# Two-batch sixteen-head attention followed by a top-1 routed expert layer

A Trainium2 kernel in raw Bass, and a series of changes to it. Each change is traced through the code, then its result is given.

The kernel runs attention for two batches of 512 tokens, sixteen heads in four groups, and then sends each token to one of eight experts with 128 slots each. The PE computes scores into the four `SC` banks from high and low halves of queries and keys, DVE takes maxima, ACT takes exponentials, and transposed probabilities come from the PE through `TP` or from DVE block transposes. The stages named `after(b, k)` form the output projection, router logits, slots and dispatch inputs. Those of the first batch are threaded through the second batch's units, except DVE's `after(0, 11)`, which runs in the tail with those of the second. `STAGE_BANK` names the PSUM bank of each stage, and counted semaphores alone order the engines over banks and buffers.

## The inputs

The reference program's inputs, by name, type and shape:

~~~text
x: float32 [2, 512, 128]
cond_8: float32 [2, 8]
L0_cond_W_up: float32 [8, 256, 128]
L0_cond_b_up: float32 [8, 256]
L0_cond_W_gate: float32 [8, 256, 128]
L0_cond_b_gate: float32 [8, 256]
L0_cond_W_down: float32 [8, 128, 256]
L0_cond_b_down: float32 [8, 128]
L0_attn_Wq: float32 [128, 128]
L0_attn_bq: float32 [128]
L0_attn_Wk: float32 [128, 128]
L0_attn_bk: float32 [128]
L0_attn_Wv: float32 [128, 128]
L0_attn_bv: float32 [128]
L0_attn_Wo: float32 [128, 128]
L0_attn_bo: float32 [128]
L0_attn_conv_w: float32 [16, 16, 3]
L0_attn_conv_b: float32 [16]
L0_cond2_W_base: float32 [128, 128]
L0_cond2_b_base: float32 [128]
L0_cond2_As: float32 [8, 16, 128]
L0_cond2_Bs: float32 [8, 128, 16]
L0_ffn_wg: float32 [128, 8]
L0_ffn_w1: float32 [8, 128, 512]
L0_ffn_b1: float32 [8, 512]
L0_ffn_w2: float32 [8, 512, 128]
L0_ffn_b2: float32 [8, 128]
~~~

## The kernel

This version passes the check below. Parts that the changes do not touch are left out, as marked.

~~~python
import numpy as np
import concourse.bass as bass
from concourse import mybir
from contextlib import ExitStack
B, S, C = 2, 512, 128
H, DH, TAPS = 16, 8, 3
E, HE, HID = 8, 256, 512
T = B * S
NT = T // 128
QT = S // 128
G = 4
NG = H // G
U = G * QT
RING = 8
AHEAD = 4
TURN = 10
AT_PE = {(0, 10): 0, (0, 12): 3, (0, 14): 2, (1, 1): 6, (1, 3): 1, (1, 6): 7, (NG - 1, 10): 4, (NG - 1, 13): 5}
AT_ACT = {(0, 11): 0, (0, 14): 3, (0, 15): 2, (1, 7): 7, (NG - 1, 11): 4, (NG - 1, 14): 5}
AT_DVE = {(0, 13): 3, (1, 2): 6, (1, 4): 1, (1, 5): 7, (1, 6): 13, (1, 9): 8, (NG - 1, 10): 9, (NG - 1, 12): 10,
          (NG - 1, 14): 5}
CAP = T // E
VW = 32
NJ = HID // 128
BQ, BK, BO, BB, CW = 0, 1, 2, 3, 4
CB = CW + H * TAPS
B1 = CB + H
WG = B1 + E * NJ
LW = WG + E
BV = LW + B
NCOLS = BV + C
WU, EB = 0, HE
WGT = EB + 5
WD = WGT + HE
EW = WD + 2 * C
ID, TRI, IO8, IP, IOTA = 0, 128, 256, 264, 272
NCONST = IOTA + E * CAP
def build(nc, cond, wexp, xT, wqkvo, lora, cols, b2row, w1, w2, consts, out, swap):
    f32, f32r = mybir.dt.float32, mybir.dt.float32r
    u32 = mybir.dt.uint32
    ALU, ACT, AX = mybir.AluOpType, mybir.ActivationFunctionType, mybir.AxisListType
    with ExitStack() as ctx:
        def sb(name, shape, dt=f32):
            return ctx.enter_context(nc.sbuf_tensor(name, shape, dt))
        def sem(name):
            return ctx.enter_context(nc.semaphore(name))
        banks = [ctx.enter_context(nc.psum_tensor(n, [128, 512], f32))
                 for n in ("sc0", "sc1", "sc2", "sc3", "tp0", "tp1", "pvbank", "misc")]
        SC, TP, PV, MISC = banks[0:4], banks[4:6], banks[6], banks[7]
        FRONT = [banks[0:4], banks[4:8]]
# ... lines 50 to 73 left out
        RAW = sb("RAW", [128, S])
# ... lines 75 to 78 left out
        V = sb("V", [128, B, QT, H, DH])
# ... lines 80 to 91 left out
        PT = sb("PT", [128, 16 * S])
        rec = sb("rec", [128, QT, 2, G // 2])
        O = sb("O", [128, QT, C])
        OT = sb("OT", [128, S])
        q32 = [RAW, OT]
        x1T, zT = yT[:, 0, :], yT[:, 1, :]
        X1 = sb("X1", [128, NT, C])
        Zh = sb("Zh", [128, NT, C], f32r)
        Zl = sb("Zl", [128, NT, C], f32r)
        lg = sb("lg", [128, QT, E])
        es = sb("es", [128, QT, E])
# ... lines 103 to 108 left out
        SR = sb("SR", [128, T])
        D = sb("D", [128, NT, T], f32r)
        EOh, EOl = Zh, Zl
        flat = PT[:, :]
        half, cross_words = 8 * S, 4 * QT * 96
        PTA = flat[:, 0:half].rearrange("p (g k c) -> p g k c", g=G, k=QT)
        PTB = flat[:, half:half + 2 * cross_words].rearrange("p (w i k c) -> p w i k c", w=2, k=QT, i=4)
        PTC = flat[:, half + 2 * cross_words:16 * S].rearrange("p (w k c) -> p w k c", w=2, k=QT)
        staging = w2s[:, :, :, :].rearrange("p e j c -> p (e j c)")
        TB = staging[:, 0:2 * cross_words].rearrange("p (w i k c) -> p w i k c", w=2, k=QT, i=4)
        PTX = staging[:, cross_words:cross_words + 2048].rearrange("p (h k c) -> p h k c", h=2, k=QT)
        Ub = [[flat[:, (4 * b + i) * 512:(4 * b + i + 1) * 512] for i in range(2)] for b in range(B)]
        Tb = [[flat[:, (4 * b + 2 + i) * 512:(4 * b + 3 + i) * 512] for i in range(2)] for b in range(B)]
        Sb_ = [[flat[:, 4096 + (4 * b + i) * 512:4096 + (4 * b + i + 1) * 512] for i in range(2)] for b in range(B)]
        Hb = [[flat[:, 4096 + (4 * b + 2 + i) * 512:4096 + (4 * b + 3 + i) * 512] for i in range(2)] for b in range(B)]
        DT = flat[:, 0:1024]
        HT = [flat[:, 1024 + 512 * i:1536 + 512 * i].rearrange("p (j s) -> p j s", j=NJ) for i in range(2)]
        CT = flat[:, 2048:3072]
        OUT = flat[:, 3072:4096].rearrange("p (t m) -> p t m", t=NT)
        COMB = [[t[:, i, :] for t in (Qh, Ql, Kh, Kl) for i in range(2)],
                [D[:, e, 0:S] for e in range(E)]]
        EO = [ta, tc_]
        STAGE_BANK = [[MISC] * 8, [TP[0], TP[1], SC[3], TP[1], MISC, PV, MISC, SC[0]]]
        names = """spare cond cmax cidx up0 up1 down0 down1 xt0 xt1 wq lora cols b2 w1 w2 cst outd
            hb bsc ones kpad vpad wefmm wefe
            mlp ut sm hm ymm yev qmm kmm vmm qev qhi qlo kev vev
            cw ac d kc hi lo sc mx ex tp tpx eva evx tb tm0 tm1 ts0 ts1 vst pv raw
            otr rcp on o2t ote wo x1 xtr xte zmm zte ztr zhi zlo lgm nl nla nr msk cum rt wfm wft wgm wge wpm wpe
            slt wze dg srm sre disp0 dsp dtea dted onr k0 kl0 eo hmm heva hevd eom eoh eol dt2
            cmb cte ftr fo""".split()
        s = {n: sem("s_" + n) for n in names}
        block = ctx.enter_context(nc.Block())
        def last_pair(b, g, u):
            return b == B - 1 and isinstance(g, int) and g == NG - 1 and u >= U // 2
        def by_blocks(b, g, u):
            return u % 8 in (0, 2, 4) and not last_pair(b, g, u)
        def by_pe(b, g, u):
            at = u % 8
            return 10 * (NG * b + g) + 5 * (u // 8) + (at // 2 if at % 2 == 0 or at < 7 or last_pair(b, g, u) else 4)
        def nth_blocks(b, g, u):
            return 6 * (NG * b + g) + 3 * (u // 8) + u % 8 // 2
# ... lines 150 to 200 left out
            def low_half(hd, n):
                pool.wait_ge(s["cw"], hd + 2)
                pool.wait_ge(s["hi"], hd + 1)
                pool.tensor_tensor(Kl[:, n, :], kc[:, n, :], Kh[:, n, :].bitcast(f32), ALU.subtract)\
                    .then_inc(s["lo"], 1)
# ... lines 206 to 245 left out
        def _(act):
# ... lines 247 to 260 left out
            def y(b):
                act.wait_ge(s["ymm"], b + 1)
                act.activation(yT[:, b, :], FRONT[b][0][:, :], ACT.Identity, bias=we[:, b, EB + 4:EB + 5])\
                    .then_inc(s["yev"], 1)
            def keys(b):
                act.wait_ge(s["kmm"], b + 1)
                act.activation(Kp[:, b, 1:S + 1], FRONT[b][1][:, :], ACT.Identity, bias=col[:, BK:BK + 1])\
                    .then_inc(s["kev"], 1)
            def high_queries(b):
                act.wait_ge(s["qev"], b + 1)
                act.activation(Qh[:, b, :], q32[b][:, :], ACT.Copy).then_inc(s["qhi"], 1)
            def high_first(hd):
                act.wait_ge(s["kc"], hd + 1)
                act.activation(Kh[:, hd, :], kc[:, hd, :], ACT.Copy).then_inc(s["hi"], 1)
# ... lines 275 to 281 left out
            def high_half(hd, n):
                act.wait_ge(s["kc"], hd + 1)
                act.wait_ge(s["sc"], QT * (hd - 1))
                act.activation(Kh[:, n, :], kc[:, n, :], ACT.Copy).then_inc(s["hi"], 1)
            def exp(n, k):
                act.wait_ge(s["mx"], n + 2)
                act.activation(Pb[:, k, :], Pb[:, k, :], ACT.Exp, bias=nbias[:, k:k + 1], scale=-1.0)\
                    .then_inc(s["ex"], 1)
            def stage_values(b, g):
                act.wait_ge(s["pv"], 2 * (NG * b + g) + 1)
                src = V[:, b, :, bass.ds(G * g, G), :] if not isinstance(g, int) else \
                    V[:, b, :, G * g:G * g + G, :]
                act.activation(Vst[:, :, :, 0:DH], src, ACT.Copy).then_inc(s["vst"], 1)
            def after(b, k):
                tiles = slice(QT * b, QT * (b + 1))
                bank = STAGE_BANK[b][k]
                by_token = bank[:, :].rearrange("p (t m) -> p t m", t=QT)
                if k == 0:
                    act.wait_ge(s["o2t"], b + 1)
                    act.activation(OT[:, :], bank[:, :], ACT.Copy).then_inc(s["ote"], 1)
                elif k == 2:
                    act.wait_ge(s["zmm"], b + 1)
                    act.activation(zT, bank[:, :], ACT.Identity, bias=bz[:, b:b + 1]).then_inc(s["zte"], 1)
                elif k == 3:
                    act.wait_ge(s["nl"], b + 1)
                    act.activation(es[:, :, :], lg[:, :, :], ACT.Exp).then_inc(s["nla"], 1)
                elif k == 4:
                    act.wait_ge(s["xtr"], b + 1)
                    act.activation(X1[:, tiles, :], by_token, ACT.Copy).then_inc(s["xte"], 1)
                elif k == 5:
                    act.wait_ge(s["ztr"], b + 1)
                    act.activation(Zh[:, tiles, :], by_token, ACT.Copy).then_inc(s["zhi"], 1)
                elif k == 7:
                    act.wait_ge(s["srm"], b + 1)
                    act.activation(SR[:, S * b:S * (b + 1)], bank[:, :], ACT.Copy).then_inc(s["sre"], 1)
            def unit(b, g, u):
                n = U * (NG * b + g) + u
                hd = H * b + G * g + u // QT
                if b == 1 and isinstance(g, int) and (g, u) in AT_ACT:
                    after(0, AT_ACT[g, u])
                if u % 2 == 1 or u % 8 == 6 and not last_pair(b, g, u):
                    nth = by_pe(b, g, u)
                    bank = TP[1 if last_pair(b, g, u) else by_pe(0, 0, u) % 2]
                    half_tile = u % QT // 2
                    dst = PTA[:, u // QT % G, :, half_tile * 128:(half_tile + 1) * 128] if u % 2 else \
                        PTC[:, u // 8, :, :]
                    act.wait_ge(s["tp"], nth + 2)
                    act.activation(dst, bank[:, :].rearrange("p (k q) -> p k q", k=QT), ACT.Copy)\
                        .then_inc(s["eva"], 1)
                if not isinstance(g, int) or n + AHEAD < U * NG * B:
                    exp(n + AHEAD, (u + AHEAD) % RING)
                if u % QT == 3 and (not isinstance(g, int) or hd + 3 < B * H):
                    high_half(hd + 3, (u // QT + 1) % 2)
                if u == 9:
                    stage_values(b, g)
# ... lines 337 to 342 left out
                elif u == 9:
                    act.wait_ge(s["vev"], B)
                    act.wait_ge(s["vpad"], 2)
                unit(0, 0, u)
            act.wait_ge(s["ones"], 1)
            act.wait_ge(s["cst"], 16)
            act.activation(ones_r[:, :], ones[:, :], ACT.Copy).then_inc(s["onr"], 1)
            act.activation(tri_r[:, :], cst[:, TRI:TRI + 128], ACT.Copy).then_inc(s["onr"], 1)
            with act.Fori(0, NG - 1) as g:
                for u in range(TURN, U + TURN):
                    unit(0, g + u // U, u % U)
            for u in range(TURN, U):
                unit(0, NG - 1, u)
            for u in range(NG * U):
                unit(1, u // U, u % U)
            for k in (0, 2, 3, 5):
                after(1, k)
            act.wait_ge(s["dsp"], 1)
            act.activation(DT[:, 0:512], SC[0][:, :], ACT.Copy).then_inc(s["dtea"], 1)
            def hidden(e):
                act.wait_ge(s["hmm"], e + 1)
                if e >= 2:
                    act.wait_ge(s["eom"], e - 1)
                for j in range(NJ):
                    act.activation(HT[0][:, j, :], SC[2][:, j * 128:(j + 1) * 128], ACT.Relu,
                                   bias=col[:, B1 + NJ * e + j:B1 + NJ * e + j + 1]).then_inc(s["heva"], 1)
            hidden(0)
            after(1, 7)
            after(1, 4)
            for e in range(E):
                if e % 2 == 1 and e + 1 < E:
                    hidden(e + 1)
                act.wait_ge(s["eo"], e + 1)
                act.activation(EOh[:, e, :], EO[e % 2][:, 0:C], ACT.Copy).then_inc(s["eoh"], 1)
            for i in range(NT // 2):
                act.wait_ge(s["cmb"], 1 + i // 2)
                act.activation(CT[:, i * 256:(i + 1) * 256], (PV, MISC)[i // 2][:, i % 2 * 256:(i % 2 + 1) * 256],
                               ACT.Copy).then_inc(s["cte"], 1)
        @block.vector
        def _(dve):
            dve.memset(nbias[:, 0:1], 0.0)
            dve.memset(nbias[:, 1:2], 0.0).then_inc(s["raw"], 1)
            dve.memset(nbias[:, 2:3], 0.0).then_inc(s["mx"], 1)
            dve.memset(nbias[:, 3:4], 0.0).then_inc(s["on"], 1)
# ... lines 387 to 399 left out
            for b in range(B):
                dve.wait_ge(s[f"up{b}"], 16)
                dve.tensor_scalar(hb[:, b, :], we[:, b, EB:EB + 2], 0.5, None, ALU.mult).then_inc(s["hb"], 1)
                dve.wait_ge(s["wefmm"], B)
                dve.tensor_tensor(weff[:, b, :], MISC[:, b * C:(b + 1) * C], lo_w[:, 2, :], ALU.add)\
                    .then_inc(s["wefe"], 1)
            def middle_tap(hd, b, o, n):
# ... lines 407 to 425 left out
            def queries(b):
                dve.wait_ge(s["qmm"], b + 1)
                dve.tensor_scalar(q32[b][:, :], FRONT[b][2][:, :], col[:, BQ:BQ + 1], -float(DH) ** -0.5,
                                  ALU.add, ALU.mult).then_inc(s["qev"], 1)
            def low_queries(b):
                dve.wait_ge(s["qhi"], b + 1)
                dve.tensor_tensor(Ql[:, b, :], q32[b][:, :], Qh[:, b, :].bitcast(f32), ALU.subtract)\
                    .then_inc(s["qlo"], 1)
# ... lines 434 to 461 left out
            def raw_out(b, g):
                dve.wait_ge(s["pv"], 2 * (NG * b + g) + 1)
                dve.wait_ge(s["otr"], NG * b + g)
                dve.tensor_copy(RAW[:, :], PV[:, :]).then_inc(s["raw"], 1)
            def normalise(b, g):
                dve.wait_ge(s["otr"], NG * b + g + 1)
# ... lines 468 to 479 left out
            def over_experts(a):
                return a.rearrange("p (t a) -> p t a", a=1).broadcast_to([128, QT, E])
            io8 = cst[:, IO8:IO8 + E].rearrange("p (a e) -> p a e", a=1).broadcast_to([128, QT, E])
            lmax, ssum, gmax, idx, pos, s1 = (r1[:, i, :] for i in range(6))
            def after(b, k):
                tiles = slice(QT * b, QT * (b + 1))
                bank = MISC if k > 7 else STAGE_BANK[b][k]
                n = [9 * b + {6: 4, 13: 7}.get(k, 0)]
                def step(ins):
                    n[0] += 1
                    ins.then_inc(s["nr"], 1)
                    dve.wait_ge(s["nr"], n[0])
                if k == 1:
                    dve.wait_ge(s["wo"], b + 1)
                    dve.scalar_tensor_tensor(x1T, bank[:, :], col[:, BO:BO + 1], xTs[:, S * b:S * (b + 1)],
                                             ALU.add, ALU.add).then_inc(s["x1"], 1)
                elif k == 5:
                    dve.wait_ge(s["zhi"], b + 1)
                    dve.tensor_tensor(Zl[:, tiles, :], bank[:, :].rearrange("p (t m) -> p t m", t=QT),
                                      Zh[:, tiles, :].bitcast(f32), ALU.subtract).then_inc(s["zlo"], 1)
                elif k == 3:
                    L = bank[:, 0:QT * E].rearrange("p (t e) -> p t e", e=E)
                    dve.wait_ge(s["lgm"], b + 1)
                    step(dve.tensor_reduce(lmax, L, AX.X, ALU.max))
                    step(dve.tensor_tensor(eq[:, :, :], L, over_experts(lmax), ALU.is_equal))
                    step(dve.scalar_tensor_tensor(eq[:, :, :], eq[:, :, :], -float(E), io8, ALU.mult, ALU.add))
                    step(dve.tensor_reduce(idx, eq[:, :, :], AX.X, ALU.min))
                    dve.scalar_tensor_tensor(mask[:, tiles, :], io8, -float(E), over_experts(idx),
                                             ALU.add, ALU.is_equal).then_inc(s["msk"], 1)
                    dve.tensor_tensor(lg[:, :, :], L, over_experts(lmax), ALU.subtract).then_inc(s["nl"], 1)
                elif k == 6:
                    dve.wait_ge(s["cum"], b + 1)
                    cum = bank[:, 64:64 + QT * E].rearrange("p (t e) -> p t e", e=E)
                    step(dve.tensor_tensor(eq[:, :, :], cum, mask[:, tiles, :].bitcast(f32), ALU.mult))
                    step(dve.tensor_reduce(pos, eq[:, :, :], AX.X, ALU.add))
                    step(dve.scalar_tensor_tensor(s1, idx, float(CAP), pos, ALU.mult, ALU.add))
                    dve.scalar_tensor_tensor(slot[:, tiles], pos, float(CAP), s1, ALU.is_le, ALU.mult)\
                        .then_inc(s["slt"], 1)
                elif k == 13:
                    dve.wait_ge(s["nla"], b + 1)
                    step(dve.tensor_reduce(ssum, es[:, :, :], AX.X, ALU.add))
                    step(dve.reciprocal(gmax, ssum))
                    dve.scalar_tensor_tensor(gval[:, tiles], pos, float(CAP), gmax, ALU.is_le, ALU.mult)\
                        .then_inc(s["rt"], 1)
                elif k == 7:
                    dve.wait_ge(s["slt"], b + 1)
                    per_token = slot[:, tiles].rearrange("p (q a) -> p q a", a=1).broadcast_to([128, QT, 128])
                    dve.tensor_tensor(diag[:, :, :], ident.rearrange("p (a c) -> p a c", a=1)
                                      .broadcast_to([128, QT, 128]), per_token, ALU.mult).then_inc(s["dg"], 1)
                elif k in (8, 9, 10, 11):
                    t = QT * b + k - 8
                    dve.wait_ge(s["slt"], b + 1)
                    dve.tensor_scalar(D[:, t, :], cst[:, IOTA:IOTA + T], slot[:, t:t + 1], None, ALU.is_equal)\
                        .then_inc(s["disp0"], 1)
# ... lines 534 to 553 left out
            def unit(b, g, u):
                n = U * (NG * b + g) + u
                m, j = u + AHEAD, u // QT
                if not (isinstance(g, int) and b + g == 0):
                    if u == 8:
                        raw_out(b, g)
                    elif u == 9:
                        normalise(b, g)
                if b == 1 and isinstance(g, int) and (g, u) in AT_DVE:
                    after(0, AT_DVE[g, u])
                if not isinstance(g, int) or n + AHEAD < U * NG * B:
                    over = isinstance(g, int) and G * g + m // QT >= H
                    if not isinstance(g, int) or n >= 4:
                        gone = (b, g, u - 4) if u >= 4 else (b, g - 1, u + U - 4)
                        if by_blocks(*gone):
                            dve.wait_ge(s["tb"], nth_blocks(*gone) + 1)
                        elif last_pair(*gone) and u % 2 == 0:
                            dve.wait_ge(s["tpx"], (u - 4 - U // 2) // 2 + 1)
                        else:
                            dve.wait_ge(s["tp"], by_pe(*gone) + 2)
                    maximum(n + AHEAD, m % RING, G * g + m // QT - (H if over else 0))
                half_tile, w = u % QT // 2, u // (2 * QT)
                if last_pair(b, g, u) and u % 2 == 0:
                    dve.wait_ge(s["tpx"], (u - U // 2) // 2 + 1)
                    if u == U // 2:
                        dve.wait_ge(s["ts1"], 16 * (B * NG - 1))
                    dve.tensor_copy(PTX[:, j % 2, :, half_tile * 128:(half_tile + 1) * 128],
                                    TP[0][:, :].rearrange("p (k q) -> p k q", k=QT))\
                        .then_inc(s["evx"], 1)
                elif by_blocks(b, g, u):
                    if u % (2 * QT) == 0 and (not isinstance(g, int) or b + g > 0):
                        dve.wait_ge(s[f"ts{w}"], 16 * (NG * b + g))
                    dve.wait_ge(s["ex"], n + 2)
                    at = 64 * (j % 2) + 32 * half_tile
                    dve.transpose(TB[:, w, :, :, at:at + 32].rearrange("p i k c -> p k i c"),
                                  Pb[:, u % RING, :].rearrange("p (k i c) -> p k i c", i=4, c=32)).then_inc(s["tb"], 1)
                if u % QT == 2 and (not isinstance(g, int) or H * b + G * g + j + 3 < B * H):
                    over = isinstance(g, int) and G * g + j + 3 >= H
                    middle_tap(H * b + G * g + j + 3, b + 1 if over else b,
                               G * g + j + 3 - (H if over else 0), (j + 1) % 2)
# ... lines 594 to 615 left out
            def spread(e, b):
                dve.tensor_scalar(COMB[b][e], SR[:, S * b:S * (b + 1)], cst[:, IP + e:IP + e + 1],
                                  None, ALU.is_equal).then_inc(s["dt2"], 1)
            dve.wait_ge(s["pv"], 4 * NG + 1)
            dve.wait_ge(s["otr"], B * NG)
            dve.tensor_copy(RAW[:, 0:384], PV[:, 0:384]).then_inc(s["raw"], 1)
            dve.wait_ge(s["pv"], 4 * NG + 2)
            dve.tensor_copy(RAW[:, 384:512], SC[3][:, 0:128]).then_inc(s["raw"], 1)
            dve.wait_ge(s["sre"], 1)
            spread(0, 0)
            spread(1, 0)
            normalise(1, NG)
            after(0, 11)
            for e in range(2, 6):
                spread(e, 0)
            for k in (3, 6, 8, 5, 9, 10, 11):
                after(1, k)
            dve.wait_ge(s["dsp"], 2)
            dve.tensor_copy(DT[:, 512:1024], SC[1][:, :]).then_inc(s["dted"], 1)
            for k in (1, 7, 13):
                after(1, k)
            spread(6, 0)
            spread(7, 0)
            dve.wait_ge(s["b2"], 16)
            for e in range(E):
                if e % 2 == 0:
                    dve.wait_ge(s["hmm"], e + 2)
                    if e >= 2:
                        dve.wait_ge(s["eom"], e)
                    for j in range(NJ):
                        at = B1 + NJ * (e + 1) + j
                        dve.tensor_scalar(HT[1][:, j, :], SC[3][:, j * 128:(j + 1) * 128],
                                          col[:, at:at + 1], 0.0, ALU.add, ALU.max).then_inc(s["hevd"], 1)
                if e == 0:
                    dve.wait_ge(s["sre"], 2)
                spread(e, 1)
                dve.wait_ge(s["eom"], e + 1)
                if e >= 2:
                    dve.wait_ge(s["eoh"], e - 1)
                    dve.wait_ge(s["eol"], e - 1)
                dve.tensor_tensor(EO[e % 2][:, 0:C], TP[e % 2][:, 0:C], b2s[:, e * C:(e + 1) * C], ALU.add)\
                    .then_inc(s["eo"], 1)
                dve.wait_ge(s["eoh"], e + 1)
                dve.tensor_tensor(EOl[:, e, :], EO[e % 2][:, 0:C], EOh[:, e, :].bitcast(f32), ALU.subtract)\
                    .then_inc(s["eol"], 1)
            for t in range(NT):
                dve.wait_ge(s["ftr"], t // 2 + 1)
                dve.scalar_tensor_tensor(OUT[:, t, :], SC[t // 2][:, t % 2 * 128:(t % 2 + 1) * 128],
                                         gval[:, t:t + 1], X1[:, t, :], ALU.mult, ALU.add).then_inc(s["fo"], 1)
        @block.tensor
        def _(pe):
            def keep_busy(bank, n):
                for _ in range(n):
                    pe.matmul(bank[:, 0:128], ones[:, :], ones[:, :], start=True, stop=True)
            pe.wait_ge(s["ones"], 1)
            keep_busy(SC[0], 10)
            pe.wait_ge(s["lora"], 16)
            for b in range(B):
                pe.wait_ge(s["bsc"], b + 1)
                pe.matmul(MISC[:, b * C:(b + 1) * C], lo_w[:, 0, :], bs[:, b, :], start=True, stop=True)\
                    .then_inc(s["wefmm"], 1)
            for b in range(B):
                pe.wait_ge(s[f"xt{b}"], 16)
                pe.wait_ge(s[f"up{b}"], 16)
                for i in range(4):
# ... lines 681 to 685 left out
                    pe.matmul(FRONT[b][i][:, :], we[:, b, at:at + 128], xTs[:, S * b:S * (b + 1)],
                              start=True, stop=True).then_inc(s["mlp"], 1)
            pe.wait_ge(s["wq"], 16)
            def gated(b):
# ... lines 690 to 695 left out
            def project(b):
                bank = FRONT[b]
                pe.wait_ge(s["yev"], b + 1)
                pe.matmul(bank[1][:, :], wq[:, 1, :], yT[:, b, :], start=True, stop=True).then_inc(s["kmm"], 1)
                pe.matmul(bank[2][:, :], wq[:, 0, :], yT[:, b, :], start=True, stop=True).then_inc(s["qmm"], 1)
                for k in range(QT):
                    mm = pe.matmul(bank[3][:, k * 128:(k + 1) * 128], yT[:, b, k * 128:(k + 1) * 128], wq[:, 2, :],
                                   start=True, stop=True)
                mm.then_inc(s["vmm"], 1)
            gated(0)
# ... lines 706 to 708 left out
            def scores(n, hd, b, u):
# ... lines 710 to 715 left out
                pe.wait_ge(s["mx"], n - 2)
                pe.matmul(SC[k][:, :], ql, Kh[:, h2, :], start=True, stop=False)
                pe.matmul(SC[k][:, :], qh, Kl[:, h2, :], start=False, stop=False)
                pe.matmul(SC[k][:, :], qh, Kh[:, h2, :], start=False, stop=True).then_inc(s["sc"], 1)
            def outputs(pair, w, gi):
                pe.wait_ge(s["eva"], 5 * pair + 6)
# ... lines 722 to 742 left out
            def last_outputs(l):
                bank = (PV[:, 256:384], SC[3][:, 0:128])[l]
                pe.wait_ge(s["evx"], 3 + l)
                pe.wait_ge(s["eva"], 10 * B * NG - 1 + l)
                for k in range(QT):
                    for f in range(2):
                        for i in range(2):
                            at = 32 * (2 * f + i)
                            x = (PTX[:, i, k], PTA[:, 2 + i, k])[f][:, 128 * l:128 * l + 128]
                            mm = pe.matmul(bank[at:at + VW, :], Vst[:, k, 2 + i, :], x,
                                           start=(k == 0), stop=(k == QT - 1))
                mm.then_inc(s["pv"], 1)
            def turn(bank, src, name):
                for q in range(QT):
                    mm = pe.transpose(bank[:, q * 128:(q + 1) * 128], src(q), ident)
                mm.then_inc(s[name], 1)
            def by_token(b, g):
                pe.wait_ge(s["on"], 2 * (NG * b + g) - 1)
                if b and not isinstance(g, int):
                    pe.wait_ge(s["sre"], 1)
                elif b:
                    pe.wait_ge(s["sre" if g else "wze"], 1 if g else 2)
                pe.wait_ge(s["vev"], B)
                pe.wait_ge(s["raw"], NG * b + g + 1)
                turn(MISC, lambda j: RAW[:, j * 128:(j + 1) * 128], "otr")
            def project_x(b):
                if b == 0:
                    pe.wait_ge(s["ote"], b + 1)
                pe.matmul(STAGE_BANK[b][2][:, :], weff[:, b, :], xTs[:, S * b:S * (b + 1)], start=True, stop=False)
            def gate_inputs(b):
                bank = STAGE_BANK[b][3]
                if b == 0:
                    pe.wait_ge(s["on"], 2 * NG + 1)
                    pe.wait_ge(s["wge"], B + 1)
                    pe.wait_ge(s["wpe"], 1)
                pe.matmul(bank[:, 0:QT * E].rearrange("p (t e) -> p t e", e=E), ones[:, :],
                          bzg[:, b:b + 1, :].broadcast_to([128, QT, E]), start=True, stop=False)
                for q in range(QT):
                    pe.matmul(bank[:, q * E:(q + 1) * E], xTs[:, S * b + q * 128:S * b + (q + 1) * 128],
                              weffg[:, b, :], start=False, stop=False)
            def earlier_tiles(at):
                for p in range(QT):
                    pe.matmul(at, ones_r[:, :], mask[:, p:p + 1, :].broadcast_to([128, QT, E]),
                              start=(p == 0), stop=False)
            def weights(k):
                at = MISC[:, B * C + B:B * C + B + B * E].rearrange("p (b e) -> p b e", e=E)
                if k == 0:
                    pe.wait_ge(s["vev"], B)
                    for i in range(B):
                        mm = pe.transpose(MISC[:, i * C:(i + 1) * C], weff[:, i, :], ident)
                    mm.then_inc(s["wfm"], 1)
                elif k == 1:
                    pe.wait_ge(s["wft"], 1)
                    for i in range(B):
                        pe.matmul(MISC[:, i * C:(i + 1) * C], wq[:, 4, :], weff[:, i, :], start=True, stop=True)
                        pe.matmul(MISC[:, B * C + i:B * C + i + 1], weff[:, i, :], col[:, BO:BO + 1],
                                  start=True, stop=True)
                        mm = pe.matmul(at[:, i, :], weffT[:, i, :], col[:, WG:WG + E], start=True, stop=True)
                    mm.then_inc(s["wgm"], 1)
                else:
                    pe.wait_ge(s["wge"], B + 1)
                    for i in range(B):
                        mm = pe.matmul(at[:, i, :], wq[:, 4, :], weffg[:, i, :], start=True, stop=True)
                    mm.then_inc(s["wpm"], 1)
            def after(b, k):
                bank = MISC if k > 7 else STAGE_BANK[b][k]
                if k == 0:
                    pe.wait_ge(s["on"], 2 * NG * (b + 1) + 1)
                    turn(bank, lambda q: O[:, q, :], "o2t")
                elif k == 1:
                    pe.wait_ge(s["slt"] if b == 0 else s["nl"], b + 1)
                    pe.wait_ge(s["ote"], b + 1)
                    pe.matmul(bank[:, :], wq[:, 3, :], OT[:, :], start=True, stop=True).then_inc(s["wo"], 1)
                elif k == 2:
                    if b == 0:
                        pe.wait_ge(s["nl"], 1)
                        project_x(b)
                    pe.wait_ge(s["ote"], b + 1)
                    pe.wait_ge(s["wze"], 2)
                    pe.matmul(bank[:, :], wz[:, b, :], OT[:, :], start=False, stop=True).then_inc(s["zmm"], 1)
                elif k == 3:
                    pe.wait_ge(s["ote"], b + 1)
                    if b == 0:
                        gate_inputs(b)
                    for q in range(QT):
                        mm = pe.matmul(bank[:, q * E:(q + 1) * E], OT[:, q * 128:(q + 1) * 128], wzg[:, b, :],
                                       start=False, stop=(q == QT - 1))
                    mm.then_inc(s["lgm"], 1)
                elif k == 4:
                    pe.wait_ge(s["x1"], b + 1)
                    if b == 0:
                        pe.wait_ge(s["on"], 2 * (2 * NG - 1) + 1)
                    else:
                        pe.wait_ge(s["slt"], 2)
                    turn(bank, lambda q: x1T[:, q * 128:(q + 1) * 128], "xtr")
                elif k == 5:
                    if b == 0:
                        pe.wait_ge(s["xte"], 1)
                    pe.wait_ge(s["zte"], b + 1)
                    turn(bank, lambda q: zT[:, q * 128:(q + 1) * 128], "ztr")
                elif k == 6:
                    at = bank[:, 64:64 + QT * E].rearrange("p (t e) -> p t e", e=E)
                    if b == 0:
                        pe.wait_ge(s["zte"], 1)
                        pe.wait_ge(s["onr"], 2)
                    else:
                        earlier_tiles(at)
                    pe.wait_ge(s["msk"], b + 1)
                    mm = pe.matmul(at, tri_r[:, :], mask[:, QT * b:QT * (b + 1), :], start=(b == 0), stop=False)
                    for p in range(QT * b, QT * (b + 1) - 1):
                        first = p + 1 - QT * b
                        mm = pe.matmul(at[:, first:, :], ones_r[:, :],
                                       mask[:, p:p + 1, :].broadcast_to([128, QT - first, E]),
                                       start=False, stop=(p == QT * (b + 1) - 2))
                    mm.then_inc(s["cum"], 1)
                elif k == 7:
                    pe.wait_ge(s["dg"], b + 1)
                    pe.wait_ge(s["x1"], b + 1)
                    pe.matmul(bank[:, :], ones_r[:, :], diag[:, :, :], start=True, stop=True).then_inc(s["srm"], 1)
            def unit(b, g, u):
                gi = NG * b + g
                n, m = U * gi + u, u + AHEAD
                if not isinstance(g, int) or n + AHEAD < U * NG * B:
                    over = isinstance(g, int) and G * g + m // QT >= H
                    scores(n + AHEAD, H * b + G * g + m // QT, b + 1 if over else b, m)
                if not by_blocks(b, g, u):
                    pe.wait_ge(s["ex"], n + 2)
                    nth = by_pe(b, g, u)
                    if last_pair(b, g, u):
                        bank = TP[u % 2]
                        if u % 2 == 0 and u > U // 2:
                            pe.wait_ge(s["evx"], (u - U // 2) // 2)
                        else:
                            pe.wait_ge(s["eva"], nth + 1)
                    else:
                        bank = TP[by_pe(0, 0, u) % 2]
                        if not isinstance(g, int) or nth > 0:
                            pe.wait_ge(s["eva"], nth)
                    for k in range(QT):
                        mm = pe.transpose(bank[:, k * 128:(k + 1) * 128],
                                          Pb[:, u % RING, k * 128:(k + 1) * 128], ident)
                    mm.then_inc(s["tpx" if last_pair(b, g, u) and u % 2 == 0 else "tp"], 1)
                if u == U // 2 - 1 and not (isinstance(g, int) and b + g == 0):
                    outputs(2 * gi - 1, 1, gi - 1)
                elif u == U - 1:
                    outputs(2 * gi, 0, gi)
                if u == 8 and not (isinstance(g, int) and b + g == 0):
                    by_token(b, g)
                if b == 1 and isinstance(g, int) and (g, u) in AT_PE:
                    after(0, AT_PE[g, u])
            pe.wait_ge(s["qhi"], 1)
            pe.wait_ge(s["qlo"], 1)
            pe.wait_ge(s["hi"], 1)
            pe.wait_ge(s["kl0"], 1)
            for k in range(AHEAD):
                if k == AHEAD - 1:
                    pe.wait_ge(s["vev"], 1)
                qh, ql = Qh[:, 0, k * 128:(k + 1) * 128], Ql[:, 0, k * 128:(k + 1) * 128]
                pe.matmul(SC[k][:, :], ql, Kh[:, 0, :], start=True, stop=False)
                pe.matmul(SC[k][:, :], qh, Kl[:, 0, :], start=False, stop=False)
                pe.matmul(SC[k][:, :], qh, Kh[:, 0, :], start=False, stop=True).then_inc(s["sc"], 1)
            pe.wait_ge(s["cst"], 16)
            pe.transpose(TP[0][:, 0:128], ones[:, :], ident).then_inc(s["tp"], 1)
            pe.transpose(TP[0][:, 128:256], ones[:, :], ident).then_inc(s["pv"], 1)
            pe.transpose(TP[0][:, 256:384], ones[:, :], ident).then_inc(s["otr"], 1)
            pe.wait_ge(s["kev"], B)
            for u in range(TURN):
                unit(0, 0, u)
                if u in (5, 7, 9):
                    weights((u - 5) // 2)
            pe.wait_ge(s["qev"], B)
            with pe.Fori(0, NG - 1) as g:
                for u in range(TURN, U + TURN):
                    unit(0, g + u // U, u % U)
            pe.wait_ge(s["qhi"], B)
            pe.wait_ge(s["qlo"], B)
            for u in range(TURN, U):
                unit(0, NG - 1, u)
            for u in range(NG * U):
                unit(1, u // U, u % U)
            last_outputs(0)
            def dispatch(t, h):
                pe.wait_ge(s["disp0"], t + 1)
                pe.wait_ge(s["zhi"], t // QT + 1)
                pe.matmul(SC[h][:, :], Zh[:, t, :], D[:, t, 512 * h:512 * (h + 1)], start=(t == 0), stop=False)
                pe.wait_ge(s["zlo"], t // QT + 1)
                mm = pe.matmul(SC[h][:, :], Zl[:, t, :], D[:, t, 512 * h:512 * (h + 1)],
                               start=False, stop=(t == NT - 1))
                if t == NT - 1:
                    mm.then_inc(s["dsp"], 1)
            pe.wait_ge(s["mx"], U * NG * B + 1)
            pe.wait_ge(s["zlo"], 1)
            dispatch(0, 0)
            dispatch(0, 1)
            last_outputs(1)
            gate_inputs(1)
            pe.wait_ge(s["on"], 2 * B * NG - 1)
            for i in range(QT):
                pe.wait_ge(s["raw"], B * NG + (1 if i < QT - 1 else 2))
                mm = pe.transpose(MISC[:, i * 128:(i + 1) * 128], RAW[:, i * 128:(i + 1) * 128], ident)
            mm.then_inc(s["otr"], 1)
            project_x(1)
            after(1, 0)
            dispatch(1, 0)
            after(1, 3)
            after(1, 2)
            dispatch(1, 1)
            after(1, 6)
            dispatch(2, 0)
            after(1, 5)
            dispatch(2, 1)
            dispatch(3, 0)
            dispatch(3, 1)
            after(1, 1)
            for t in range(QT, NT):
                for h in range(2):
                    dispatch(t, h)
            def up(e):
                pe.wait_ge(s["dtea" if e < E // 2 else "dted"], 1)
                if e >= 2:
                    pe.wait_ge(s[("heva", "hevd")[e % 2]], NJ * (e // 2))
                for j in range(NJ):
                    mm = pe.matmul(SC[2 + e % 2][:, j * 128:(j + 1) * 128], w1s[:, e, j * 128:(j + 1) * 128],
                                   DT[:, e * CAP:(e + 1) * CAP], start=True, stop=True)
                mm.then_inc(s["hmm"], 1)
            def down(e):
                if e >= 2:
                    pe.wait_ge(s["eol"], e - 1)
                bank = TP[e % 2][:, 0:C]
                for j in range(NJ):
                    pe.wait_ge(s[("heva", "hevd")[e % 2]], NJ * (e // 2) + j + 1)
                    mm = pe.matmul(bank, HT[e % 2][:, j, :], w2s[:, e, j, :], start=(j == 0), stop=(j == NJ - 1))
                mm.then_inc(s["eom"], 1)
            def combine(e):
                pe.wait_ge(s["eol"], e + 1)
                pe.wait_ge(s["dt2"], E + e + 1)
                for b, bank in enumerate((PV, MISC)):
                    m = COMB[b][e]
                    pe.matmul(bank[:, :], EOl[:, e, :], m, start=(e == 0), stop=False)
                    mm = pe.matmul(bank[:, :], EOh[:, e, :], m, start=False, stop=(e == E - 1))
                    if e == E - 1:
                        mm.then_inc(s["cmb"], 1)
            pe.wait_ge(s["w1"], 16)
            pe.wait_ge(s["w2"], 16)
            up(0)
            up(1)
            after(1, 7)
            after(1, 4)
            for e in range(E):
                down(e)
                if e + 2 < E:
                    up(e + 2)
                if e:
                    combine(e - 1)
            combine(E - 1)
            for i in range(NT // 2):
                pe.wait_ge(s["cte"], i + 1)
                for t in range(2 * i, 2 * i + 2):
                    mm = pe.transpose(SC[i][:, t % 2 * 128:(t % 2 + 1) * 128], CT[:, t * 128:(t + 1) * 128], ident)
                mm.then_inc(s["ftr"], 1)
def kernel(**a):
    import concourse.bacc as bacc
    from concourse.bass_utils import run_bass_kernel_spmd
# ... lines 1006 to 1041 left out
    arrays = {"in_" + k: np.ascontiguousarray(v) for k, v in arrays.items()}
    nc = bacc.Bacc("TRN2", target_bir_lowering=False, num_devices=1)
    args = [nc.dram_tensor(k, v.shape, mybir.dt.from_np(v.dtype), kind="ExternalInput").ap()
            for k, v in arrays.items()]
    out = nc.dram_tensor("out", (T, C), mybir.dt.float32, kind="ExternalOutput").ap()
    swap = nc.dram_tensor("swap", (128, 2, 4, 384), mybir.dt.float32, kind="Internal").ap()
# ... lines 1048 to 1051 left out
~~~

## The check

Each version is built for the chip and then run in the instruction-level simulator with its race detector on. The run must end, and the outputs must be finite and agree with the reference within bounds. A version can fail by a data race (a PSUM bank conflict among them), a semaphore race, a deadlock, NaN or inf, wrong values, a read of memory that it has not written, or a refusal by the build. The simulator fills memory that was never written with NaN and refuses most reads of bytes that still belong to an earlier tile.

## Change 1, to the kernel above

~~~diff
--- before.py
+++ after.py
@@ -128,7 +128,7 @@
         COMB = [[t[:, i, :] for t in (Qh, Ql, Kh, Kl) for i in range(2)],
                 [D[:, e, 0:S] for e in range(E)]]
         EO = [ta, tc_]
-        STAGE_BANK = [[MISC] * 8, [TP[0], TP[1], SC[3], TP[1], MISC, PV, MISC, SC[0]]]
+        STAGE_BANK = [[MISC] * 8, [TP[0], SC[2], SC[3], TP[1], MISC, PV, SC[2], TP[0]]]
         names = """spare cond cmax cidx up0 up1 down0 down1 xt0 xt1 wq lora cols b2 w1 w2 cst outd
             hb bsc ones kpad vpad wefmm wefe
             mlp ut sm hm ymm yev qmm kmm vmm qev qhi qlo kev vev
@@ -355,7 +355,7 @@
                 unit(0, NG - 1, u)
             for u in range(NG * U):
                 unit(1, u // U, u % U)
-            for k in (0, 2, 3, 5):
+            for k in (0, 2, 3, 4, 5):
                 after(1, k)
             act.wait_ge(s["dsp"], 1)
             act.activation(DT[:, 0:512], SC[0][:, :], ACT.Copy).then_inc(s["dtea"], 1)
@@ -366,9 +366,8 @@
                 for j in range(NJ):
                     act.activation(HT[0][:, j, :], SC[2][:, j * 128:(j + 1) * 128], ACT.Relu,
                                    bias=col[:, B1 + NJ * e + j:B1 + NJ * e + j + 1]).then_inc(s["heva"], 1)
+            after(1, 7)
             hidden(0)
-            after(1, 7)
-            after(1, 4)
             for e in range(E):
                 if e % 2 == 1 and e + 1 < E:
                     hidden(e + 1)
@@ -628,14 +627,12 @@
             after(0, 11)
             for e in range(2, 6):
                 spread(e, 0)
-            for k in (3, 6, 8, 5, 9, 10, 11):
-                after(1, k)
-            dve.wait_ge(s["dsp"], 2)
-            dve.tensor_copy(DT[:, 512:1024], SC[1][:, :]).then_inc(s["dted"], 1)
-            for k in (1, 7, 13):
+            for k in (3, 1, 5, 6, 8, 9, 10, 11, 7, 13):
                 after(1, k)
             spread(6, 0)
             spread(7, 0)
+            dve.wait_ge(s["dsp"], 2)
+            dve.tensor_copy(DT[:, 512:1024], SC[1][:, :]).then_inc(s["dted"], 1)
             dve.wait_ge(s["b2"], 16)
             for e in range(E):
                 if e % 2 == 0:
@@ -810,7 +807,8 @@
                     pe.wait_ge(s["on"], 2 * NG * (b + 1) + 1)
                     turn(bank, lambda q: O[:, q, :], "o2t")
                 elif k == 1:
-                    pe.wait_ge(s["slt"] if b == 0 else s["nl"], b + 1)
+                    if b == 0:
+                        pe.wait_ge(s["slt"], 1)
                     pe.wait_ge(s["ote"], b + 1)
                     pe.matmul(bank[:, :], wq[:, 3, :], OT[:, :], start=True, stop=True).then_inc(s["wo"], 1)
                 elif k == 2:
@@ -832,18 +830,14 @@
                     pe.wait_ge(s["x1"], b + 1)
                     if b == 0:
                         pe.wait_ge(s["on"], 2 * (2 * NG - 1) + 1)
-                    else:
-                        pe.wait_ge(s["slt"], 2)
                     turn(bank, lambda q: x1T[:, q * 128:(q + 1) * 128], "xtr")
                 elif k == 5:
                     if b == 0:
                         pe.wait_ge(s["xte"], 1)
-                    pe.wait_ge(s["zte"], b + 1)
                     turn(bank, lambda q: zT[:, q * 128:(q + 1) * 128], "ztr")
                 elif k == 6:
                     at = bank[:, 64:64 + QT * E].rearrange("p (t e) -> p t e", e=E)
                     if b == 0:
-                        pe.wait_ge(s["zte"], 1)
                         pe.wait_ge(s["onr"], 2)
                     else:
                         earlier_tiles(at)
@@ -923,10 +917,8 @@
             last_outputs(0)
             def dispatch(t, h):
                 pe.wait_ge(s["disp0"], t + 1)
-                pe.wait_ge(s["zhi"], t // QT + 1)
-                pe.matmul(SC[h][:, :], Zh[:, t, :], D[:, t, 512 * h:512 * (h + 1)], start=(t == 0), stop=False)
-                pe.wait_ge(s["zlo"], t // QT + 1)
-                mm = pe.matmul(SC[h][:, :], Zl[:, t, :], D[:, t, 512 * h:512 * (h + 1)],
+                pe.matmul(SC[h][:, :], Zl[:, t, :], D[:, t, 512 * h:512 * (h + 1)], start=(t == 0), stop=False)
+                mm = pe.matmul(SC[h][:, :], Zh[:, t, :], D[:, t, 512 * h:512 * (h + 1)],
                                start=False, stop=(t == NT - 1))
                 if t == NT - 1:
                     mm.then_inc(s["dsp"], 1)
@@ -935,28 +927,29 @@
             dispatch(0, 0)
             dispatch(0, 1)
             last_outputs(1)
-            gate_inputs(1)
             pe.wait_ge(s["on"], 2 * B * NG - 1)
             for i in range(QT):
                 pe.wait_ge(s["raw"], B * NG + (1 if i < QT - 1 else 2))
                 mm = pe.transpose(MISC[:, i * 128:(i + 1) * 128], RAW[:, i * 128:(i + 1) * 128], ident)
             mm.then_inc(s["otr"], 1)
+            dispatch(1, 0)
+            dispatch(1, 1)
+            after(1, 0)
             project_x(1)
-            after(1, 0)
-            dispatch(1, 0)
-            after(1, 3)
-            after(1, 2)
-            dispatch(1, 1)
+            gate_inputs(1)
+            for k in (3, 2, 1, 4, 5):
+                after(1, k)
+            dispatch(2, 0)
+            dispatch(2, 1)
+            keep_busy(TP[0], 4)
             after(1, 6)
-            dispatch(2, 0)
-            after(1, 5)
-            dispatch(2, 1)
             dispatch(3, 0)
             dispatch(3, 1)
-            after(1, 1)
+            keep_busy(TP[0], 3)
             for t in range(QT, NT):
                 for h in range(2):
                     dispatch(t, h)
+            after(1, 7)
             def up(e):
                 pe.wait_ge(s["dtea" if e < E // 2 else "dted"], 1)
                 if e >= 2:
@@ -986,8 +979,7 @@
             pe.wait_ge(s["w2"], 16)
             up(0)
             up(1)
-            after(1, 7)
-            after(1, 4)
+            pe.wait_ge(s["sre"], B)
             for e in range(E):
                 down(e)
                 if e + 2 < E:
~~~

The change reassigns second-batch stage banks, reorders the tail on three engines, and drops several of the PE's waits, among them those on `zte` and, inside `dispatch`, those on `zhi` and `zlo`. Two things are to be checked: whether ACT has written `zT` before the PE's `after(b, 5)` transposes it in each batch, and whether `disp0` and the remaining waits order `Zh` and `Zl` before every `dispatch` that reads them.

For `b == 0`, `after(0, 5)` waits for `xte` 1. ACT issues `after(0, 2)` before `after(0, 4)` on a strict FIFO, so `zT` is written. For `b == 1`, `ote` 2 is the ACT copy before that write and `x1` 2 is DVE's, so nothing covers it: a fault in the tail. `Zh` and `Zl` hold: `zlo` 1 precedes `dispatch(0, 0)`, and DVE runs `after(1, 5)` before `after(1, 8)` raises `disp0` to 5.

A fault met earlier lies in the unit loop, in the PE's `after(0, 6)` at (1, 1), which lost its `zte` wait. `STAGE_BANK[0]` is `MISC` throughout. ACT's `after(0, 2)` reads `MISC` at the start of unit (0, 15). In unit (1, 1) the PE asks for `eva` 50. ACT's units raise `eva` 79 times while `last_outputs(1)` waits for 80, so one increment precedes them, and 50 reaches only unit 14's eviction. `ex` 83 reaches no later `exp` than unit 14's, and `msk` 1 is DVE's. The matmul into `MISC` columns 64 to 95 is unordered against ACT's read of that bank.

Verdict: it fails with a data race.

Result: the version failed with a data race.

~~~text
PsumBankConflict: PSUM bank conflict (core 0): PE WRITE(misc) and the earlier Activation READ(misc) both use PSUM bank 7, partitions 0-31, and nothing orders them: the earlier instruction is Activation instruction #183 and engine PE is only synchronized with Activation instructions through #181. Two engines may not access one 2048-byte PSUM bank within the same 32-partition quadrant at the same time, reads included and whether or not their bytes overlap (here partitions 0-127 on Activation and 0-127 on PE): the bank is one single-ported RAM per partition and the hardware does not arbitrate. On trn2 the NEFF runs to completion and NRT reports TRAINIUM_NC_ERROR_TYPE_PSUM_COLLISION (NRT_EXEC_COMPLETED_WITH_ERR, code 1004), a colliding read can return corrupted data and a colliding Activation or DVE write is mostly dropped; measured for every pairing of a PE write, an Activation read or write and a DVE read or write in one block, clean across quadrants and across banks. Order the two with a semaphore wait, or put them on different banks. (neuron-cc's scheduler fences such pairs, in a pass concourse does not run; Tile serializes the accesses to each PSUM bank.)
[cut]
~~~

## Change 2, to the kernel above

~~~diff
--- before.py
+++ after.py
@@ -128,7 +128,7 @@
         COMB = [[t[:, i, :] for t in (Qh, Ql, Kh, Kl) for i in range(2)],
                 [D[:, e, 0:S] for e in range(E)]]
         EO = [ta, tc_]
-        STAGE_BANK = [[MISC] * 8, [TP[0], TP[1], SC[3], TP[1], MISC, PV, MISC, SC[0]]]
+        STAGE_BANK = [[MISC] * 8, [TP[0], SC[2], SC[3], TP[1], MISC, PV, SC[2], TP[0]]]
         names = """spare cond cmax cidx up0 up1 down0 down1 xt0 xt1 wq lora cols b2 w1 w2 cst outd
             hb bsc ones kpad vpad wefmm wefe
             mlp ut sm hm ymm yev qmm kmm vmm qev qhi qlo kev vev
@@ -355,7 +355,7 @@
                 unit(0, NG - 1, u)
             for u in range(NG * U):
                 unit(1, u // U, u % U)
-            for k in (0, 2, 3, 5):
+            for k in (0, 2, 3, 4, 5):
                 after(1, k)
             act.wait_ge(s["dsp"], 1)
             act.activation(DT[:, 0:512], SC[0][:, :], ACT.Copy).then_inc(s["dtea"], 1)
@@ -366,9 +366,8 @@
                 for j in range(NJ):
                     act.activation(HT[0][:, j, :], SC[2][:, j * 128:(j + 1) * 128], ACT.Relu,
                                    bias=col[:, B1 + NJ * e + j:B1 + NJ * e + j + 1]).then_inc(s["heva"], 1)
+            after(1, 7)
             hidden(0)
-            after(1, 7)
-            after(1, 4)
             for e in range(E):
                 if e % 2 == 1 and e + 1 < E:
                     hidden(e + 1)
@@ -628,14 +627,12 @@
             after(0, 11)
             for e in range(2, 6):
                 spread(e, 0)
-            for k in (3, 6, 8, 5, 9, 10, 11):
-                after(1, k)
-            dve.wait_ge(s["dsp"], 2)
-            dve.tensor_copy(DT[:, 512:1024], SC[1][:, :]).then_inc(s["dted"], 1)
-            for k in (1, 7, 13):
+            for k in (3, 1, 5, 6, 8, 9, 10, 11, 7, 13):
                 after(1, k)
             spread(6, 0)
             spread(7, 0)
+            dve.wait_ge(s["dsp"], 2)
+            dve.tensor_copy(DT[:, 512:1024], SC[1][:, :]).then_inc(s["dted"], 1)
             dve.wait_ge(s["b2"], 16)
             for e in range(E):
                 if e % 2 == 0:
@@ -810,7 +807,8 @@
                     pe.wait_ge(s["on"], 2 * NG * (b + 1) + 1)
                     turn(bank, lambda q: O[:, q, :], "o2t")
                 elif k == 1:
-                    pe.wait_ge(s["slt"] if b == 0 else s["nl"], b + 1)
+                    if b == 0:
+                        pe.wait_ge(s["slt"], 1)
                     pe.wait_ge(s["ote"], b + 1)
                     pe.matmul(bank[:, :], wq[:, 3, :], OT[:, :], start=True, stop=True).then_inc(s["wo"], 1)
                 elif k == 2:
@@ -832,8 +830,6 @@
                     pe.wait_ge(s["x1"], b + 1)
                     if b == 0:
                         pe.wait_ge(s["on"], 2 * (2 * NG - 1) + 1)
-                    else:
-                        pe.wait_ge(s["slt"], 2)
                     turn(bank, lambda q: x1T[:, q * 128:(q + 1) * 128], "xtr")
                 elif k == 5:
                     if b == 0:
@@ -842,8 +838,8 @@
                     turn(bank, lambda q: zT[:, q * 128:(q + 1) * 128], "ztr")
                 elif k == 6:
                     at = bank[:, 64:64 + QT * E].rearrange("p (t e) -> p t e", e=E)
+                    pe.wait_ge(s["zte"], b + 1)
                     if b == 0:
-                        pe.wait_ge(s["zte"], 1)
                         pe.wait_ge(s["onr"], 2)
                     else:
                         earlier_tiles(at)
@@ -923,10 +919,8 @@
             last_outputs(0)
             def dispatch(t, h):
                 pe.wait_ge(s["disp0"], t + 1)
-                pe.wait_ge(s["zhi"], t // QT + 1)
-                pe.matmul(SC[h][:, :], Zh[:, t, :], D[:, t, 512 * h:512 * (h + 1)], start=(t == 0), stop=False)
-                pe.wait_ge(s["zlo"], t // QT + 1)
-                mm = pe.matmul(SC[h][:, :], Zl[:, t, :], D[:, t, 512 * h:512 * (h + 1)],
+                pe.matmul(SC[h][:, :], Zl[:, t, :], D[:, t, 512 * h:512 * (h + 1)], start=(t == 0), stop=False)
+                mm = pe.matmul(SC[h][:, :], Zh[:, t, :], D[:, t, 512 * h:512 * (h + 1)],
                                start=False, stop=(t == NT - 1))
                 if t == NT - 1:
                     mm.then_inc(s["dsp"], 1)
@@ -935,28 +929,29 @@
             dispatch(0, 0)
             dispatch(0, 1)
             last_outputs(1)
-            gate_inputs(1)
             pe.wait_ge(s["on"], 2 * B * NG - 1)
             for i in range(QT):
                 pe.wait_ge(s["raw"], B * NG + (1 if i < QT - 1 else 2))
                 mm = pe.transpose(MISC[:, i * 128:(i + 1) * 128], RAW[:, i * 128:(i + 1) * 128], ident)
             mm.then_inc(s["otr"], 1)
+            dispatch(1, 0)
+            dispatch(1, 1)
+            after(1, 0)
             project_x(1)
-            after(1, 0)
-            dispatch(1, 0)
-            after(1, 3)
-            after(1, 2)
-            dispatch(1, 1)
+            gate_inputs(1)
+            for k in (3, 2, 1, 4, 5):
+                after(1, k)
+            dispatch(2, 0)
+            dispatch(2, 1)
+            keep_busy(TP[0], 4)
             after(1, 6)
-            dispatch(2, 0)
-            after(1, 5)
-            dispatch(2, 1)
             dispatch(3, 0)
             dispatch(3, 1)
-            after(1, 1)
+            keep_busy(TP[0], 3)
             for t in range(QT, NT):
                 for h in range(2):
                     dispatch(t, h)
+            after(1, 7)
             def up(e):
                 pe.wait_ge(s["dtea" if e < E // 2 else "dted"], 1)
                 if e >= 2:
@@ -986,8 +981,7 @@
             pe.wait_ge(s["w2"], 16)
             up(0)
             up(1)
-            after(1, 7)
-            after(1, 4)
+            pe.wait_ge(s["sre"], B)
             for e in range(E):
                 down(e)
                 if e + 2 < E:
~~~

The change reassigns second-batch stage banks, reorders the tail on three engines, drops the waits inside `dispatch` on `zhi` and `zlo`, and keeps the `zte` waits. Two things are to be checked: whether `Zh` and `Zl` are complete before each `dispatch` reads them, and whether each new use of `SC[2]` and `TP[0]` begins only after the bank's previous contents have been read.

`pe.wait_ge(s["zlo"], 1)` stands before `dispatch(0, 0)`, and DVE's `after(0, 5)` waits for `zhi` 1 before raising `zlo`, which covers tiles 0 to 3. `dispatch(4, 0)` asks for `disp0` 5. The fifth increment is in DVE's `after(1, 8)`, behind `after(1, 5)`, which waits for `zhi` 2 and writes `Zl`. DVE is a strict FIFO, so both halves are complete.

`SC[2]` holds scores until `mx` 129, awaited before the tail's dispatches. `after(1, 1)` then fills it, DVE reads it and raises `x1` to 2, and `after(1, 4)` waits for that before `after(1, 6)` rewrites the bank. DVE reads those counts before raising `disp0` to 5, awaited before `up(0)`.

`TP[0]` is copied out by DVE four times in the last pair, and `last_outputs(1)` waits for `evx` 4. `after(1, 0)` refills it, and `ote` 2 precedes `keep_busy`, whose results no engine reads. ACT copies the output of `after(1, 7)` to `SR`, and `pe.wait_ge(s["sre"], B)` precedes `down(0)`. Every reuse is ordered.

Verdict: it passes the check.

Result: the version passed the check.

## Change 3, on top of change 2

~~~diff
--- before.py
+++ after.py
@@ -834,7 +834,6 @@
                 elif k == 5:
                     if b == 0:
                         pe.wait_ge(s["xte"], 1)
-                    pe.wait_ge(s["zte"], b + 1)
                     turn(bank, lambda q: zT[:, q * 128:(q + 1) * 128], "ztr")
                 elif k == 6:
                     at = bank[:, 64:64 + QT * E].rearrange("p (t e) -> p t e", e=E)
~~~

The change removes the PE's wait on `zte` from `after(b, 5)`, leaving the `xte` wait for the first batch and the `zte` wait in `after(b, 6)`. Two things are to be checked: whether `xte` in the first batch implies that ACT has written `zT`, and whether some earlier wait in the second batch orders ACT's write of `zT` before the PE transposes it.

In the first batch ACT runs `after(0, 2)`, which writes `zT`, at (0, 15), and `after(0, 4)`, which raises `xte`, at (NG - 1, 11). ACT's queue is a strict FIFO, as the Trainium skill's page "PSUM — Partial Sum Buffer" states, so `xte` 1 implies the write. The PE also passed `zte` 1 in `after(0, 6)` at (1, 1). This place holds.

In the second batch the PE runs the stages `(3, 2, 1, 4, 5)` and reaches `after(1, 6)`, with its `zte` wait, only later. `after(1, 2)` raises `zmm` to 2, on which ACT starts writing `zT`. After that, `after(1, 1)` asks for `ote` 2, raised by the ACT copy in front of the `zT` write. `after(1, 4)` asks for `x1` 2, which DVE raises once `wo` is 2, a PE count. `after(1, 5)` itself waits for nothing when `b` is 1.

The PE is therefore ordered behind ACT's `OT` copy but not behind the next ACT instruction. The transpose into `PV` can read `zT` while it still holds the first batch's values.

Verdict: it fails with a data race.

Result: the version failed with a data race.

~~~text
RaceCondition: Single-core race (core 0)
READ(yT) without proper synchronization with prior op WRITE(yT) which is Activation instruction #276, but this READ is only synchronized with Activation instructions through #275.
Prior Instruction I-994 : ACT Activation wait:S[s_zmm]>=2 out=[dt.float32@yT_set+512:[[1024, 128], [1, 512]]] in=[dt.float32@sc3_set:[[512, 128], [1, 512]], dt.float32@bz_set+1:[[2, 128], [1, 1]], 1, 0] func=ActivationFunctionType.Identity  update:S[s_zte]++1
Current Instruction I-3486 :  PE Matmult out=[dt.float32@pvbank_set:[[512, 128], [1, 128]]] in=[dt.float32@cst_set:[[1296, 128], [1, 128]], dt.float32@yT_set+512:[[1024, 128], [1, 128]]] start_tensor_calc=True stop_tensor_calc=True is_transpose=True tile_size=(128, 128) tile_position=(0, 0) 
~~~
